# A change to a kernel

A Trainium2 kernel in raw Bass. Each change is traced through the code before it is run; then its result is given, and at the end why.

## The inputs

From the reference program:

~~~python
kernel_name = 'mk_decoder_postln_d2_seqx_r8_7b1a79'
~~~

The reference program's inputs, by name, type and shape:

~~~text
x: float32 [32, 128, 128]
ctx_1024: float32 [32, 77, 128]
fside_Bx16xSxS2_0: float32 [32, 16, 128, 77]
fside_SxS2_0: float32 [128, 77]
mask_BxS2_bf0: bool [32, 77]
L0_attn_wq: float32 [128, 128]
L0_attn_wk: float32 [128, 128]
L0_attn_wv: float32 [128, 128]
L0_attn_wo: float32 [128, 128]
L0_xattn_Wq1: float32 [8, 128, 16]
L0_xattn_Wk1: float32 [8, 128, 16]
L0_xattn_Wv1: float32 [8, 128, 16]
L0_xattn_Wo1: float32 [128, 128]
L0_xattn_Wq2: float32 [8, 128, 16]
L0_xattn_Wk2: float32 [8, 128, 16]
L0_xattn_Wv2: float32 [8, 128, 16]
L0_xattn_Wo2: float32 [128, 128]
L0_xattn_E1: float32 [64, 128]
L0_xattn_D1: float32 [128, 64]
L0_xattn_E2: float32 [64, 128]
L0_xattn_D2: float32 [128, 64]
L0_xattn_g1: float32 [128]
L0_xattn_b1: float32 [128]
L0_xattn_g2: float32 [128]
L0_xattn_b2: float32 [128]
L0_xattn_g3: float32 [128]
L0_xattn_b3: float32 [128]
L0_ffn_router_w: float32 [8, 128]
L0_ffn_router_bias: float32 [8]
L0_ffn_sw1: float32 [128, 256]
L0_ffn_sw3: float32 [128, 256]
L0_ffn_sw2: float32 [256, 128]
L0_ffn_ew1: float32 [8, 128, 128]
L0_ffn_ew2: float32 [8, 128, 128]
L1_attn_ln_w: float32 [128]
L1_attn_ln_b: float32 [128]
L1_attn_W_in: float32 [128, 512]
L1_attn_conv_w: float32 [256, 1, 4]
L1_attn_conv_b: float32 [256]
L1_attn_W_xproj: float32 [256, 40]
L1_attn_W_dt: float32 [8, 256]
L1_attn_b_dt: float32 [256]
L1_attn_A_log: float32 [256, 16]
L1_attn_D_param: float32 [256]
L1_attn_W_out: float32 [256, 128]
L1_xattn_Wq: float32 [128, 128]
L1_xattn_bq: float32 [128]
L1_xattn_Wk: float32 [128, 128]
L1_xattn_bk: float32 [128]
L1_xattn_Wv: float32 [128, 128]
L1_xattn_bv: float32 [128]
L1_xattn_Wo: float32 [128, 128]
L1_xattn_bo: float32 [128]
L1_ffn_gate_W: float32 [8, 128]
L1_ffn_W_gate: float32 [8, 512, 128]
L1_ffn_W_up: float32 [8, 512, 128]
L1_ffn_W_down: float32 [8, 128, 512]
~~~

## The kernel

This version passes the check below. Parts that the changes do not touch are left out, as marked.

~~~python
from contextlib import ExitStack
import concourse.bass as bass
import numpy as np
from concourse import mybir
F32 = mybir.dt.float32
BF16 = mybir.dt.bfloat16
ALU = mybir.AluOpType
ACT = mybir.ActivationFunctionType
AX_X = mybir.AxisListType.X
P = 128
B = 32
D = 128
GB = 4
NG = B // GB
# ... lines 15 to 19 left out
class Core:
# ... lines 21 to 26 left out
    def sems(self, prefix, names):
        made = {n: self.nc.alloc_semaphore(name=prefix + n) for n in names.split()}
        self.phase += made.values()
# ... lines 30 to 35 left out
def group(c, g):
    return c.X[:, bass.ds(g * GB, GB), :]
# ... lines 38 to 64 left out
def pipeline(eng, slot, shift, n, setup, early, prepare, step, end):
    def body(g, par, left):
        for i in range(shift, n):
            step(g, par, i, left)
            for name, stage in prepare.items():
                if left and slot[name] == i:
                    stage(g + 1, 1 - par)
            for name, stage in early.items():
                if left == 2 and slot[name] == i:
                    stage(g + 2, par)
        for i in range(shift):
            if left:
                step(g + 1, 1 - par, i, left)
            for name, stage in end.items():
                if slot[name] == i:
                    stage(g, par)
    setup()
    for stages, g in ((early, 0), (prepare, 0), (early, 1)):
        for stage in stages.values():
# ... lines 84 to 86 left out
    with eng.Fori(0, NG // 2 - 1) as k:
# ... lines 88 to 91 left out
def attention(c, tag, cross, W, wsem, wcount, xsem=None, loads=None):
# ... lines 93 to 96 left out
    UN = 2 * GB
    VB = HG * (32 + DH)
    SCALE = DH ** -0.5
    s = c.sems(tag, "xs xTp xT kp rot q k bd vp v z s_ready mx ma d e sm rr ex rTp ptp pt o_ready oT yp yr y2 xw cs cTp cT am rc amg " + LN_SEMS)
# ... lines 101 to 119 left out
    Y = sb("Y", [P, GB, D])
# ... lines 121 to 130 left out
    def bank(i, rows=P, n=512):
        return PS[0:rows, i, 0:n]
# ... lines 133 to 136 left out
    def schedule(eng, prelude, body):
        prelude()
        with eng.Fori(0, NG // 2 - 1) as i:
# ... lines 140 to 143 left out
    with nc.Block() as block:
        @block.sync
        def _(sp):
            if loads is not None:
                loads(sp)
            if cross:
                sp.dma_start(Cs[:, :, :], c.dram["ctx"][:, 0:GB, :]).then_inc(s["cs"], 16)
                with sp.Fori(1, NG) as g:
# ... lines 152 to 154 left out
        def _(pool):
            def rows(g):
                nc.gpsimd.tensor_copy(Xs[:, :, :], group(c, g)).then_inc(s["xs"], 1)
            def keys(g, par):
                if cross:
                    nc.gpsimd.tensor_tensor(am[:, par], padr[:, bass.ds(g * GB, GB), :], am8[:, :].rearrange("p (o k) -> p o k", o=1).to_broadcast([P, GB, S2]), ALU.add).then_inc(s["amg"], 1)
                    pool.wait_ge(s["k"], g + 1)
                else:
                    pool.wait_ge(s["rot"], g * 4 + 2)
                    nc.gpsimd.tensor_tensor(flat(kT[:, :, :]), R[:, 0, :], R[:, 1, :], ALU.add).then_inc(s["k"], 1)
                    pool.wait_ge(s["k"], g + 1)
                for j in range(HG):
                    nc.gpsimd.tensor_tensor(flat(BD[:, par, j]), flat(kT[:, :, :]), W["hmask"][:, j:j + 1].to_broadcast([D, GB * KL]), ALU.mult).then_inc(s["bd"], 1)
                if not cross:
                    pool.wait_ge(s["rot"], g * 4 + 4)
                    nc.gpsimd.tensor_tensor(QM[:, par, :], R[:, 2, :], R[:, 3, :], ALU.add).then_inc(s["q"], 1)
            def prelude():
# ... lines 172 to 176 left out
                rows(0)
                pool.wait_ge(wsem, wcount)
# ... lines 179 to 183 left out
                keys(0, 0)
# ... lines 185 to 187 left out
                rows(1)
            def body(g, par, left):
                if left:
                    if left == 2:
                        pool.wait_ge(s["xTp"], g + 2)
                        rows(g + 2)
                    keys(g + 1, 1 - par)
                if cross:
                    nc.gpsimd.tensor_tensor(XB[:, :, :], group(c, g), W["bo"][:, :].rearrange("p (o d) -> p o d", o=1).to_broadcast([P, GB, D]), ALU.add).then_inc(s["y2"], 1)
# ... lines 197 to 202 left out
        def _(act):
            def exps(g, u):
                act.wait_ge(s["d"], g * UN + u + 1)
                nc.scalar.activation(E[:, u % 2], DD[:, u % 2], ACT.Exp, scale=SCALE).then_inc(s["e"], 1)
# ... lines 207 to 209 left out
            def values(g, par):
                act.wait_ge(s["vp"], g + 1)
                nc.scalar.copy(V[:, par].rearrange("p m (j c) -> p m j c", c=32 + DH)[:, :, :, 0:DH], bank(AUX).rearrange("p (m j d) -> p m j d", j=HG, d=DH)).then_inc(s["v"], 1)
            def context(g):
                act.wait_ge(s["cTp"], g + 1)
                nc.scalar.copy(flat(cT[:, :, :]), bank(AUX, D, GB * S2)).then_inc(s["cT"], 1)
            def keys(g):
                act.wait_ge(s["kp"], g * 2 + 1)
                act.wait_ge(s["bd"], g * HG)
                nc.scalar.activation(flat(kT[:, :, :]), bank(AUX, D, GB * S2), ACT.Identity, bias=W["bk"][:, 0:1]).then_inc(s["k"], 1)
            def queries(g, par):
                act.wait_ge(s["kp"], g * 2 + 2)
                for gp in range(4):
                    ins = nc.scalar.activation(QM[:, par, gp, :], bank(AUX), ACT.Identity, scale=W["gmask"][:, gp:gp + 1], bias=bqm[:, gp:gp + 1])
                ins.then_inc(s["q"], 1)
# ... lines 225 to 227 left out
            def slot(g, u, left):
# ... lines 229 to 231 left out
                if u + 1 < UN or left:
                    act.wait_ge(s["sm"], g * UN + u)
                    exps(g + (u + 1) // UN, (u + 1) % UN)
            def prelude():
                act.wait_ge(wsem, wcount)
# ... lines 237 to 239 left out
                if cross:
                    context(0)
                    act.wait_ge(s["am"], 3)
                    first_keys()
                    queries(0, 0)
                else:
                    values(0, 0)
                exps(0, 0)
                act.wait_ge(s["ptp"], 1)
                nc.scalar.copy(PT[:, 0], PS[0:KL, 4:6, :].rearrange("p i (h q) -> p (i h) q", q=P)).then_inc(s["pt"], 1)
                exps(0, 1)
                x_transposed(1)
            def body(g, par, left):
                for u in range(1, UN):
                    slot(g, u, left)
                    if left:
                        if cross:
                            if u == 1:
                                context(g + 1)
                            if u == 2:
                                keys(g + 1)
                            if u == 3:
                                queries(g + 1, 1 - par)
                        elif u == 6:
                            values(g + 1, 1 - par)
# ... lines 265 to 272 left out
        def _(dve):
            def less_max(g, par, u):
                hf, b = u % 2, u // 2
                at = g * UN + u + 1
# ... lines 277 to 279 left out
                dve.wait_ge(s["s_ready"], at)
                if not (isinstance(g, int) and g == 0 and u < 2):
                    dve.wait_ge(s["e"], at - 2)
                if cross:
# ... lines 284 to 287 left out
                    dve.wait_ge(s["ma"], at)
                    nc.vector.tensor_reduce(m, d, AX_X, ALU.max).then_inc(s["mx"], 1)
                    dve.wait_ge(s["mx"], at)
                    nc.vector.tensor_tensor(d, d, mb, ALU.subtract).then_inc(s["d"], 1)
                else:
                    nc.vector.tensor_reduce(m, units(hf), AX_X, ALU.max).then_inc(s["mx"], 1)
                    dve.wait_ge(s["mx"], at)
                    nc.vector.tensor_tensor(d, units(hf), mb, ALU.subtract).then_inc(s["d"], 1)
            def sums(g, u):
                dve.wait_ge(s["e"], g * UN + u + 1)
                nc.vector.tensor_reduce(sm[:, u * HU:(u + 1) * HU], E[:, u % 2], AX_X, ALU.add).then_inc(s["sm"], 1)
# ... lines 299 to 303 left out
            def values(g, par):
                dve.wait_ge(s["vp"], g + 1)
                for b in range(GB):
                    ins = nc.vector.tensor_tensor(V[:, par, 4 * b:4 * b + 4].rearrange("p m (j c) -> p m j c", c=32 + DH)[:, :, :, 0:DH],
                                                  PS[0:KL, AUX, b * D:(b + 1) * D].rearrange("p (m j d) -> p m j d", j=HG, d=DH),
                                                  W["bv"][0:KL, :].rearrange("p (m j d) -> p m j d", j=HG, d=DH), ALU.add)
                ins.then_inc(s["v"], 1)
            def prelude():
                dve.wait_ge(wsem, wcount)
# ... lines 313 to 316 left out
                if cross:
                    values(0, 0)
# ... lines 319 to 321 left out
                less_max(0, 0, 0)
                less_max(0, 0, 1)
                sums(0, 0)
                less_max(0, 0, 2)
                sums(0, 1)
                if not cross:
                    rotate(1, 0)
            def body(g, par, left):
                for u in range(2, UN):
                    if u + 1 < UN:
                        less_max(g, par, u + 1)
                        sums(g, u)
                    else:
                        sums(g, u)
                        dve.wait_ge(s["sm"], g * UN + UN)
                        nc.vector.reciprocal(rr[:, :], sm[:, :]).then_inc(s["rr"], 1)
                        if left:
                            less_max(g + 1, 1 - par, 0)
                    if left:
                        if cross:
                            if u == 4:
                                values(g + 1, 1 - par)
# ... lines 344 to 348 left out
                if left:
                    less_max(g + 1, 1 - par, 1)
                    dve.wait_ge(s["rr"], g + 1)
                    sums(g + 1, 0)
                dve.wait_ge(s["yp"], g + 1)
                if cross:
                    dve.wait_ge(s["y2"], g + 1)
                nc.vector.tensor_tensor(flat(Y[:, :, :]), bank(AUX), flat(XB[:, :, :] if cross else group(c, g)), ALU.add).then_inc(s["yr"], 1)
                dve.wait_ge(s["yr"], g + 1)
                ln_stats(dve, nc, Y, ln, s, g + 1)
                if left:
                    less_max(g + 1, 1 - par, 2)
                    sums(g + 1, 1)
                    if left == 2 and not cross:
                        rotate(g + 2, 0)
                ln_apply(dve, nc, group(c, g), Y, ln, s, g + 1, s["xw"])
            schedule(dve, prelude, body)
        @block.tensor
        def _(pe):
# ... lines 368 to 422 left out
            def outputs(g, par, u):
                hf, b = u % 2, u // 2
                pe.wait_ge(s["pt"], g * UN + u + 1)
                if u == 0:
                    pe.wait_ge(s["v"], g + 1)
                for h in [i % 2 * HG + i // 2 for i in range(HU)]:
                    gp, j = 2 * hf + h // HG, h % HG
                    ins = nc.tensor.matmul(PS[32 * gp:32 * gp + 32, OUT, b * P:(b + 1) * P], V[:, par, b * 4 + gp, 32 * j:32 * j + 32], PT[:, u % 2, h, :],
                                           start=(j == 0), stop=(j == HG - 1))
                ins.then_inc(s["o_ready"], 1)
            def prelude():
                pe.wait_ge(wsem, wcount)
# ... lines 435 to 444 left out
                outputs(0, 0, 0)
                transpose_x(1)
            def body(g, par, left):
                for u in range(1, UN):
# ... lines 449 to 473 left out
                    outputs(g, par, u)
# ... lines 475 to 482 left out
                if left:
                    outputs(g + 1, 1 - par, 0)
# ... lines 485 to 490 left out
def linear_attention_block(c, W, wsem, wcount, out):
# ... lines 492 to 496 left out
    LANES = 2
    NI = NG // LANES
# ... lines 499 to 503 left out
    class Lane:
        def __init__(self, i):
            sb = lambda n, sh, dt=F32: c.sb(f"x{i}_" + n, sh, dt, ctx)
            self.i = i
            self.s = c.sems(f"x{i}_", "ys cs cTp cT yTp yT q kv vs mx d e sm rc pk pq a bda sTp sT bm tt o y2 n b "
                            "d1 hs d2 x " + LN_SEMS)
            self.Y = sb("Y", [P, GB, D])
            self.Y2 = sb("Y2", [P, GB, D])
            self.YT = sb("YT", [D, T])
            self.Cs = sb("Cs", [S2, GB, D])
            self.cT = sb("cT", [D, GB, S2])
            self.DD = sb("DD", [P, 2, GB, D])
            self.E = sb("E", [P, 2, GB, D])
            self.mx = sb("mx", [P, 2, GB * H])
            self.sm = sb("sm", [P, 2, GB * H])
            self.V = sb("V", [P, GB, D])
            self.BDA = sb("BDA", [D, GB, D])
            self.sT = sb("sT", [D, T])
            self.TT = sb("TT", [P, 2, GB * 4, W16])
            self.hs = sb("hs", [HID, T])
            self.ln = {k: (v if k in ("half", "eps") else sb("ln_" + k, v.shape)) for k, v in c.ln.items()}
        def bank(self, k, r=P):
            return PS[0:r, 4 * self.i + k, :]
        def part(self, k, r, b, n=D):
            return PS[r, 4 * self.i + k, b * n:(b + 1) * n]
# ... lines 529 to 540 stand in the diff
            for L in lanes:
                sp.dma_start(L.Cs[:, :, :], c.dram["ctx"][:, L.i * GB:(L.i + 1) * GB, :]).then_inc(L.s["cs"], 16)
            with sp.Fori(1, NI) as g:
                for L in lanes:
                    sp.wait_ge(L.s["cTp"], g)
                    sp.dma_start(L.Cs[:, :, :], c.dram["ctx"][:, bass.ds((g * LANES + L.i) * GB, GB), :]).then_inc(L.s["cs"], 16)
        @block.gpsimd
        def _(pool):
            def keys(k):
                def stage(L, g):
                    K = KL[k]
                    pool.wait_ge(L.s["rc"], g * 2 + k)
                    nc.gpsimd.tensor_tensor(heads(L.DD[0:K, 1]), heads(L.E[0:K, 1]), each(L.sm[0:K, 1, :], K), ALU.mult).then_inc(L.s["pk"], 1)
                return stage
            def rstd(k):
                def stage(L, g):
                    ln_rstd(pool, nc, L.ln, L.s, g * 4 + k)
                return stage
            def setup():
# ... lines 560 to 576 stand in the diff
                act.wait_ge(wsem, wcount)
                act.wait_ge(wp, 2)
                nc.scalar.copy(M[:, :, :], PS[:, 0, 0:2 * D].rearrange("p (i d) -> p i d", i=2)).then_inc(ws, 1)
            def context(L, g):
                act.wait_ge(L.s["cTp"], g + 1)
                nc.scalar.copy(flat(L.cT[:, :, :]), L.bank(2)[:, 0:GB * S2]).then_inc(L.s["cT"], 1)
            def y_transposed(k):
                def stage(L, g):
                    act.wait_ge(L.s["yTp"], g * 3 + k)
                    if k < 3:
                        nc.scalar.copy(L.YT[:, :].rearrange("p (b w a) -> p b w a", b=GB, w=W8), L.bank(3).rearrange("p (b a w) -> p b w a", b=GB, w=W8)).then_inc(L.s["yT"], 1)
                    else:
                        nc.scalar.copy(L.YT[:, :], L.bank(3)).then_inc(L.s["yT"], 1)
                return stage
            def values(k):
                def stage(L, g):
                    act.wait_ge(L.s["kv"], g * 2 + k)
                    nc.scalar.copy(flat(L.V[0:KL[k], :, :]), L.bank(2, KL[k])).then_inc(L.s["vs"], 1)
                return stage
            def exps(k, i):
                def stage(L, g):
                    n = P if i == 0 else KL[k]
                    act.wait_ge(L.s["d"], g * 4 + (2 * k + i - 1))
                    nc.scalar.activation(flat(L.E[0:n, i]), flat(L.DD[0:n, i]), ACT.Exp, scale=DH ** -0.25).then_inc(L.s["e"], 1)
                return stage
            def softmax_transposed(k):
                def stage(L, g):
                    act.wait_ge(L.s["sTp"], g * 2 + k)
                    nc.scalar.copy(L.sT[:, :], L.bank(3)).then_inc(L.s["sT"], 1)
                return stage
            def hidden(L, g):
# ... lines 608 to 614 stand in the diff
                def stage(L, g):
                    n = P if i == 0 else KL[k]
                    at = g * 4 + (2 * k + i - 1)
                    src = L.bank(i, n).rearrange("p (m d) -> p m d", d=DH)
                    dve.wait_ge(L.s["q" if i == 0 else "kv"], g * 2 + k)
                    nc.vector.tensor_reduce(L.mx[0:n, i, :], src, AX_X, ALU.max).then_inc(L.s["mx"], 1)
                    dve.wait_ge(L.s["mx"], at)
                    nc.vector.tensor_tensor(heads(L.DD[0:n, i]), src, each(L.mx[0:n, i, :], n), ALU.subtract).then_inc(L.s["d"], 1)
                return stage
            def sums(k):
                def stage(L, g):
                    K = KL[k]
                    for i, n in ((0, P), (1, K)):
                        dve.wait_ge(L.s["e"], g * 4 + (2 * k + i - 1))
                        nc.vector.tensor_reduce(L.mx[0:n, i, :], heads(L.E[0:n, i]), AX_X, ALU.add).then_inc(L.s["sm"], 1)
                    dve.wait_ge(L.s["sm"], g * 4 + 2 * k)
                    if K < P:
                        nc.vector.reciprocal(L.sm[:, 0, :], L.mx[:, 0, :])
                    nc.vector.reciprocal(L.sm[0:K, 1, :] if K < P else L.sm[:, :, :], L.mx[0:K, 1, :] if K < P else L.mx[:, :, :]).then_inc(L.s["rc"], 1)
                    dve.wait_ge(L.s["rc"], g * 2 + k)
                    nc.vector.tensor_tensor(heads(L.DD[:, 0]), heads(L.E[:, 0]), each(L.sm[:, 0, :], P), ALU.mult).then_inc(L.s["pq"], 1)
                return stage
            def diagonal(k):
                def stage(L, g):
                    dve.wait_ge(L.s["a"], g * 2 + k)
                    nc.vector.tensor_tensor(L.BDA[:, :, :], bd(L.bank(2)), row(W["bdm"][:, :]), ALU.mult).then_inc(L.s["bda"], 1)
                return stage
            def reshape(k):
                def stage(L, g):
                    dve.wait_ge(L.s["bm"], g * 2 + k)
                    nc.vector.transpose(L.TT[:, :, :, :].rearrange("p w m a -> p m w a"), L.bank(0).rearrange("p (m w a) -> p m w a", w=2, a=W16)).then_inc(L.s["tt"], 1)
                return stage
            def residual(k, done, bk):
                def stage(L, g):
                    dve.wait_ge(L.s[done], g * (1 if k == 3 else 2) + (1 if k == 3 else k))
                    nc.vector.tensor_tensor(flat(L.Y2[:, :, :]), L.bank(bk), flat(L.Y[:, :, :]), ALU.add).then_inc(L.s["y2"], 1)
                    dve.wait_ge(L.s["y2"], g * 4 + k)
                    ln_stats(dve, nc, L.Y2, L.ln, L.s, g * 4 + k)
                return stage
            def post_norm(k):
                def stage(L, g):
                    dve.wait_ge(L.s["mv"], g * 4 + k)
                    for b in range(GB):
                        ins = nc.vector.scalar_tensor_tensor(L.Y2[:, b, :], L.Y2[:, b, :], L.ln["mv"][:, b, 0:1], W[f"g{k}"][:, :], ALU.subtract, ALU.mult)
                    ins.then_inc(L.s["n"], 1)
                    dve.wait_ge(L.s["n"], g * 3 + k)
                    dve.wait_ge(L.s["rs"], g * 4 + k)
                    for b in range(GB):
                        ins = nc.vector.scalar_tensor_tensor(L.Y[:, b, :], L.Y2[:, b, :], L.ln["rs"][:, b:b + 1], W[f"b{k}"][:, :], ALU.mult, ALU.add)
                    ins.then_inc(L.s["b"], 1)
                return stage
            def outer_sum(L, g):
                dve.wait_ge(L.s["b"], g * 3 + 3)
                nc.vector.tensor_tensor(L.Y2[:, :, :], L.Y[:, :, :], group(c, g * LANES + L.i), ALU.add).then_inc(L.s["y2"], 1)
                dve.wait_ge(L.s["y2"], g * 4 + 4)
                ln_stats(dve, nc, L.Y2, L.ln, L.s, g * 4 + 4)
# ... lines 671 to 677 stand in the diff
                for b in range(GB):
                    ins = nc.tensor.transpose(L.part(k, slice(0, P), b, rows), src[0:rows, b, :], c.identf[0:rows, 0:rows])
                ins.then_inc(L.s[done], 1)
            def context(L, g):
                pe.wait_ge(L.s["cs"], g * 16 + 16)
                transposes(L, 2, L.Cs, "cTp", S2)
            def y_transposed(k):
                def stage(L, g):
                    if k == 1:
                        pe.wait_ge(L.s["ys"], g + 1)
                    else:
                        pe.wait_ge(L.s["b"], g * 3 + (k - 1))
                    transposes(L, 3, L.Y, "yTp")
                return stage
            def queries(k):
                def stage(L, g):
                    pe.wait_ge(L.s["yT"], g * 3 + k)
                    for b in range(GB):
                        q = L.part(0, slice(0, P), b)
                        ins = nc.tensor.matmul(q, L.YT[:, b * P:(b + 1) * P], W[f"wq{k}"][:, :], start=True, stop=k == 2)
                        if k == 1:
                            ins = nc.tensor.matmul(q, c.identb[:, :], W["qmask"][:, :], start=False, stop=True)
                    ins.then_inc(L.s["q"], 1)
                return stage
            def keys_values(k):
                def stage(L, g):
                    pe.wait_ge(L.s["cT"], g + 1)
                    for i in (0, 1):
                        for b in range(GB):
                            src = L.YT[:, b * P:(b + 1) * P] if k == 1 else L.cT[:, b, :]
                            ins = nc.tensor.matmul(L.part(1 + i, slice(0, KL[k]), b), src, W[f"wkv{k}"][:, i, :], start=True, stop=True)
                    ins.then_inc(L.s["kv"], 1)
                return stage
            def softmax_transposed(k):
                def stage(L, g):
                    pe.wait_ge(L.s["pq"], g * 2 + k)
                    transposes(L, 3, L.DD[:, 0], "sTp")
                return stage
            def products(k):
                def stage(L, g):
                    K = KL[k]
                    pe.wait_ge(L.s["pk"], g * 2 + k)
                    pe.wait_ge(L.s["vs"], g * 2 + k)
                    for b in range(GB):
                        ins = nc.tensor.matmul(L.part(2, slice(0, P), b), L.DD[0:K, 1, b, :], L.V[0:K, b, :], start=True, stop=True)
                    ins.then_inc(L.s["a"], 1)
                return stage
            def outputs(k):
                def stage(L, g):
                    pe.wait_ge(L.s["sT"], g * 2 + k)
                    pe.wait_ge(L.s["bda"], g * 2 + k)
                    for b in range(GB):
                        ins = nc.tensor.matmul(L.part(0, slice(0, P), b), L.sT[:, b * P:(b + 1) * P], L.BDA[:, b, :], start=True, stop=True)
                    ins.then_inc(L.s["bm"], 1)
                return stage
            def projection(k):
                def stage(L, g):
                    pe.wait_ge(L.s["tt"], g * 2 + k)
                    for b in range(GB):
                        for hl in (0, 1):
                            for w in (0, 1):
                                rows = L.TT[:, w, 4 * b:4 * b + 4, :].rearrange("p f a -> p (f a)")
                                ins = nc.tensor.matmul(L.part(1, slice(64 * hl, 64 * hl + 64), b), rows, W[f"wo{k}"][:, hl, w, :],
                                                       start=(w == 0), stop=(w == 1))
                    ins.then_inc(L.s["o"], 1)
                return stage
            def setup():
                pe.wait_ge(wsem, wcount)
                for i in (1, 2):
                    nc.tensor.matmul(PS[:, 0, (i - 1) * D:i * D], W[f"e{i}"][:, :], W[f"d{i}"][:, :], start=True, stop=True).then_inc(wp, 1)
                pe.wait_ge(ws, 1)
            def hidden(L, g):
                pe.wait_ge(L.s["yT"], g * 3 + 3)
                nc.tensor.matmul(L.bank(1), M[:, 0, :], L.YT[:, :], start=True, stop=True).then_inc(L.s["d1"], 1)
            def mlp_output(L, g):
                pe.wait_ge(L.s["hs"], g + 1)
                for b in range(GB):
# ... lines 755 to 761 stand in the diff
    n = sel.shape[1]
    idx = t["idx"][:, :].rearrange("p (o e) -> p o e", o=1).to_broadcast([P, n, 8])
    bc = lambda ap: ap.rearrange("p (n o) -> p n o", o=1).to_broadcast([P, n, 8])
    at = 0
    def step(ins):
        nonlocal at
        at += 1
        ins.then_inc(s["t"], 1)
        dve.wait_ge(s["t"], base + at)
    for src, oh in ((sel, t["oh1"]), (t["sel2"][:, :, :], t["oh2"])):
        step(nc.vector.tensor_reduce(t["m"][:, :], src, AX_X, ALU.max))
        step(nc.vector.tensor_tensor(t["key"][:, :, :], src, bc(t["m"][:, :]), ALU.is_equal))
        step(nc.vector.tensor_tensor(t["key"][:, :, :], t["key"][:, :, :], idx, ALU.mult))
        step(nc.vector.tensor_reduce(t["m"][:, :], t["key"][:, :, :], AX_X, ALU.max))
        step(nc.vector.tensor_tensor(oh[:, :, :], t["key"][:, :, :], bc(t["m"][:, :]), ALU.is_equal))
        if oh is t["oh1"]:
            step(nc.vector.scalar_tensor_tensor(t["sel2"][:, :, :], oh[:, :, :], -BIG, src, ALU.mult, ALU.add))
TOP2 = 11
def routed_ffn(c, W, wsem, wcount, out):
    nc, X, PS = c.nc, c.X, c.PS
    NE, SC = 8, 2
    SH = 2
    SLOT = {"stats": 0, "rstd": 0, "norm": 1, "gate": 2, "other": 2, "product": 2, "activate": 3, "route1": 3, "route2": 5, "route3": 6, "route4": 6,
            "shared": 6, "start": 7, "x_T": 5, "x_copy": 7, "rows": 6}
# ... lines 786 to 796 left out
    for n in ("key", "sel2", "oh1", "oh2", "ss"):
# ... lines 798 to 806 left out
    def first(g, e):
        return isinstance(g, int) and g == 0 and e < 2
    with nc.Block() as block:
        @block.gpsimd
        def _(pool):
            def rows(g, par):
                if not isinstance(g, int) or g > 0:
                    pool.wait_ge(s["xTp"], g)
                nc.gpsimd.tensor_copy(Xs[:, :, :], group(c, g)).then_inc(s["xs"], 1)
            def rstd(g, par):
                ln_rstd(pool, nc, ln, s, g + 1)
            pipeline(pool, SLOT, SH, NE, lambda: None, {"rows": rows}, {}, lambda g, par, e, left: None, {"rstd": rstd})
        @block.scalar
        def _(act):
# ... lines 821 to 828 left out
            def step(g, par, e, left):
                act.wait_ge(s["ep"], g * NE + e + 1)
                if not first(g, e):
                    act.wait_ge(s["ey"], g * NE + e - 1)
                nc.scalar.activation(G[:, e % 2, :], bank(6 + e % 2), ACT.Gelu).then_inc(s["ge"], 1)
            pipeline(act, SLOT, SH, NE, lambda: act.wait_ge(wsem, wcount), {"x_copy": x_copy}, {"activate": activate}, step, {})
        @block.vector
        def _(dve):
            def route(part):
                def stage(g, par):
                    base = {1: 0, 2: 3, 3: 3 + TOP2, 4: 3 + TOP2 + 6}[part]
                    k = base
# ... lines 841 to 852 left out
                    if part == 3:
                        step(nc.vector.tensor_tensor(t["key"][:, :, :], t["oh1"][:, :, :], t["oh2"][:, :, :], ALU.add))
                        step(nc.vector.tensor_tensor(t["ss"][:, :, :], t["key"][:, :, :], sc[:, :, :], ALU.mult))
# ... lines 856 to 859 left out
                    if part == 4:
# ... lines 861 to 863 left out
                        step(nc.vector.tensor_tensor(t["key"][:, :, :], t["key"][:, :, :], bc(den[:, 3, :]), ALU.mult))
                        step(nc.vector.tensor_tensor(comb[:, par], t["ss"][:, :, :], t["key"][:, :, :], ALU.add))
# ... lines 866 to 871 left out
            def start(g, par):
                dve.wait_ge(s["y0"], g + 1)
                nc.vector.tensor_tensor(flat(Acc[:, par]), bank(2), flat(group(c, g)), ALU.add).then_inc(s["acc0"], 1)
# ... lines 875 to 883 left out
            def norm(g, par):
                ln_apply(dve, nc, group(c, g), Acc[:, par], ln, s, g + 1, s["x"])
            pipeline(dve, SLOT, SH, NE, lambda: dve.wait_ge(wsem, wcount), {},
# ... lines 887 to 889 left out
        def _(pe):
# ... lines 891 to 918 left out
            def hidden(g, par, e):
                if not first(g, e):
                    pe.wait_ge(s["ge"], g * NE + e - 1)
                nc.tensor.matmul(bank(6 + e % 2), W["ew1"][:, e, :], xT[:, par, :], start=True, stop=True).then_inc(s["ep"], 1)
            def step(g, par, e, left):
                if isinstance(g, int) and g == 0 and e == 0:
                    hidden(0, 0, 0)
                    hidden(0, 0, 1)
                pe.wait_ge(s["ge"], g * NE + e + 1)
                if not first(g, e):
# ... lines 929 to 932 left out
                if e + 2 < NE:
                    hidden(g, par, e + 2)
                elif left:
                    hidden(g + 1, 1 - par, e + 2 - NE)
            pipeline(pe, SLOT, SH, NE, lambda: pe.wait_ge(wsem, wcount), {"x_T": transpose}, {"gate": gate, "other": other, "shared": shared}, step, {})
    c.end_phase(ctx)
PHASES[3] = routed_ffn
def state_space(c, W, wsem, wcount, out):
    nc, X, PS = c.nc, c.X, c.PS
    CH, NS, DC = 2, 16, 4
    NI = NS * CH
    ND = 4
    SH = 8
    s = c.sems("m_", "A cw wc xp0 z0 nm n xnp xnT xpc z zc sz u dtp dtr bcp hi r sp dv ab e w l t m dt du "
                     "B C dA dBu h Cs hC yacc y1 y2 yp r2 x " + LN_SEMS + " ist imv ilv irs")
# ... lines 948 to 960 left out
    L = sb("L", [P, CH, T])
# ... lines 962 to 970 left out
    ln, iln = c.ln, {k: (c.sb("m_i" + k, v.shape, F32, ctx) if k not in ("half", "eps") else v) for k, v in c.ln.items()}
# ... lines 972 to 974 left out
    SLOT = {"gated": 3, "output": 0, "residual": 5, "rstd": 4, "norm": 7, "project_z": 8, "z_copy": 14, "project_x": 10, "silus": 17, "dt_b_c": 15,
            "parts": 21, "rest": 19, "middle": 20, "last": 20, "dt": 18, "dt_bias": 24, "one_more": 23, "logs": 26,
            "rounding": 23, "softplus": 25, "inputs": 26, "inner_stats": 11, "inner_rstd": 12, "inner_norm": 18, "xn_T": 23, "xn_copy": 28}
    def first(g, i, depth):
        return isinstance(g, int) and g == 0 and i < depth
    with nc.Block() as block:
        @block.sync
        def _(sp):
            sp.dma_start(Wc[:, :, :], c.dram["w4_cwr"]).then_inc(s["cw"], 16)
        @block.gpsimd
        def _(pool):
            def setup():
                nc.gpsimd.memset(nm[:, 2, :], -1.0)
                nc.gpsimd.memset(xnT[:, :, 0:DC - 1], 0.0).then_inc(s["xp0"], 1)
                nc.gpsimd.memset(dA[:, :, :, 0:1], 0.0).then_inc(s["z0"], 1)
                pool.wait_ge(wsem, wcount)
                pool.wait_ge(s["xp0"], 1)
                pool.wait_ge(s["cw"], 16)
                nc.gpsimd.tensor_tensor(Wc[:, :, :], Wc[:, :, :], W["win"][:, 0:CH * P].rearrange("p (o e) -> p o e", o=1).to_broadcast([D, DC, CH * P]), ALU.mult).then_inc(s["wc"], 1)
# ... lines 994 to 1004 left out
            def step(g, par, i, left):
                n = i // CH
                pool.wait_ge(s["h"], g * NI + i + 1)
                pool.wait_ge(s["Cs"], g * NS + n + 1)
                if not first(g, i, ND):
                    pool.wait_ge(s["yacc"], g * NI + i - ND + 1)
# ... lines 1011 to 1013 left out
            pipeline(pool, SLOT, SH, NI, setup, {"inner_rstd": inner_norm}, {"inputs": inputs}, step, {"rstd": norm})
        @block.scalar
        def _(act):
            def setup():
                act.wait_ge(wsem, wcount)
                act.wait_ge(s["xp0"], 1)
                act.wait_ge(s["z0"], 1)
                nc.scalar.activation(A[:, :, :], W["alog"][:, :, :], ACT.Exp).then_inc(s["A"], 1)
                act.wait_ge(s["A"], 1)
                nc.scalar.activation(A[:, :, :], A[:, :, :], ACT.Copy, scale=-1.0).then_inc(s["A"], 1)
                act.wait_ge(s["A"], 2)
# ... lines 1025 to 1059 left out
            def step(g, par, i, left):
# ... lines 1061 to 1063 left out
                if not first(g, i, ND):
                    act.wait_ge(s["h"], g * NI + i - ND + 1)
                nc.scalar.activation(dA[:, i % ND, :, 1:P], bl(DT[:, par, ch, :])[:, :, 1:P], ACT.Exp, scale=A[:, ch, n:n + 1]).then_inc(s["dA"], 1)
                if ch == 1:
                    act.wait_ge(s["C"], g * NS + n + 1)
                    if not first(g, n, ND):
                        act.wait_ge(s["hC"], g * NI + CH * (n - ND + 1))
                    nc.scalar.copy(Cs[:, n % ND, :], bank(3)).then_inc(s["Cs"], 1)
            pipeline(act, SLOT, SH, NI, setup, {"inner_norm": inner_norm, "xn_copy": normalised}, {"z_copy": z_copied, "silus": silus, "parts": parts, "dt_bias": step_sizes, "logs": logs}, step, {})
        @block.vector
        def _(dve):
            def setup():
                dve.wait_ge(wsem, wcount)
                dve.wait_ge(s["xp0"], 1)
                dve.wait_ge(s["z0"], 1)
            def stats(g, par):
                ln_stats(dve, nc, group(c, g), iln, si, g + 1)
# ... lines 1081 to 1087 left out
            def last(g, par):
# ... lines 1089 to 1104 left out
            def step(g, par, i, left):
# ... lines 1106 to 1108 left out
                if ch == 0:
                    dve.wait_ge(s["B"], g * NS + n + 1)
                    if not first(g, n, 1):
                        dve.wait_ge(s["h"], g * NI + i - 1)
                u = 4 if ch == 0 else 1 + n % 2
                nc.vector.tensor_tensor(bank(u), bank(1 + n % 2), DU[:, par, ch, :], ALU.mult).then_inc(s["dBu"], 1)
                dve.wait_ge(s["dBu"], g * NI + i + 1)
                dve.wait_ge(s["dA"], g * NI + i + 1)
                if not first(g, i, ND):
                    dve.wait_ge(s["hC"], g * NI + i - ND + 1)
                nc.vector.tensor_tensor_scan(hst[:, i % ND, :], dA[:, i % ND].rearrange("p b l -> p (b l)"), bank(u), 0.0, ALU.mult, ALU.add).then_inc(s["h"], 1)
            def gated(g, par):
                dve.wait_ge(s["yacc"], g * NI + NI)
# ... lines 1122 to 1124 left out
                nc.vector.tensor_tensor(YG[:, :, :], YG[:, :, :], SZ[:, par], ALU.mult).then_inc(s["y2"], 1)
            def residual(g, par):
                dve.wait_ge(s["yp"], g + 1)
                nc.vector.scalar_tensor_tensor(flat(Xn[:, :, :]), flat(group(c, g)), 2.0, bank(7), ALU.mult, ALU.add).then_inc(s["r2"], 1)
                dve.wait_ge(s["r2"], g + 1)
                ln_stats(dve, nc, Xn, ln, s, g + 1)
            def norm(g, par):
                ln_apply(dve, nc, group(c, g), Xn, ln, s, g + 1, s["x"])
            pipeline(dve, SLOT, SH, NI, setup, {"inner_stats": stats},
                     {"rest": rest, "middle": middle, "last": last, "one_more": one_more, "rounding": rounding, "softplus": softplus}, step,
                     {"gated": gated, "residual": residual, "norm": norm})
        @block.tensor
        def _(pe):
            def setup():
                pe.wait_ge(wsem, wcount)
                pe.wait_ge(s["wc"], 1)
# ... lines 1141 to 1171 left out
            def spread_b(g, par, n):
                if n == 0:
                    pe.wait_ge(s["sp"], g * 3 + 3)
                if not first(g, n, 2):
                    pe.wait_ge(s["h"], g * NI + CH * (n - 1))
                nc.tensor.matmul(bank(1 + n % 2), W["sel"][:, n:n + 1].to_broadcast([96, P]), hi[:, par, :], start=True, stop=True).then_inc(s["B"], 1)
            def spread_c(g, par, n):
                if n == 0:
                    pe.wait_ge(s["sp"], g * 3 + 3)
                if not first(g, n, 1):
                    pe.wait_ge(s["Cs"], g * NS + n)
                nc.tensor.matmul(bank(3), W["sel"][:, NS + n:NS + n + 1].to_broadcast([96, P]), hi[:, par, :], start=True, stop=True).then_inc(s["C"], 1)
            def step(g, par, i, left):
# ... lines 1185 to 1200 left out
                pe.wait_ge(s["hC"], g * NI + i + 1)
                nc.tensor.matmul(bank(5 + ch), c.identf[:, :], hC[:, i % ND, :], start=(n == 0), stop=(n == NS - 1)).then_inc(s["yacc"], 1)
            def output(g, par):
                pe.wait_ge(s["y2"], g + 1)
# ... lines 1205 to 1208 left out
            pipeline(pe, SLOT, SH, NI, setup, {"xn_T": transposed}, {"project_z": project_z, "project_x": project_x, "dt_b_c": dt_b_c, "dt": step_sizes}, step,
# ... lines 1210 to 1212 left out
def context_attention(c, W, wsem, wcount, out):
    attention(c, "k_", True, W, wsem, wcount)
PHASES[5] = context_attention
def sinkhorn_ffn(c, W, wsem, wcount, out):
    nc, X, PS = c.nc, c.X, c.PS
    NE, F, ITERS, SK_EPS = 8, 512, 20, 0.05
# ... lines 1219 to 1221 left out
    RB = 4
# ... lines 1223 to 1231 left out
    gs = list(c.sems("e_", " ".join(f"g{i}" for i in range(RB))).values())
    ys = list(c.sems("e_", " ".join(f"y{i}" for i in range(RB))).values())
    yl = list(c.sems("e_", " ".join(f"l{i}" for i in range(RB))).values())
# ... lines 1235 to 1243 left out
    for n, (sh, dt) in late_weights().items():
        W[n] = sb("w_" + n, sh, dt)
    for n in ("key", "sel2", "oh1", "oh2"):
# ... lines 1247 to 1270 left out
    rows = lambda ap: ap.rearrange("p (b o) -> p b o", o=1).to_broadcast([P, B, NE])
# ... lines 1272 to 1277 left out
    with nc.Block() as block:
        @block.sync
        def _(sp):
# ... lines 1281 to 1283 left out
            for n in late_weights():
                full = tuple(slice(None) for _ in W[n].shape)
                sp.dma_start(W[n][full], c.dram[f"w6_{n}"]).then_inc(s["we" if n in ("wg", "wu", "wd") else "wl"], 16)
            for i in range(NT - RB, NT):
                sp.wait_ge(ys[i % RB], landed(i))
# ... lines 1289 to 1296 left out
            for g in range(NG):
# ... lines 1298 to 1300 left out
                sp.dma_start(out[g * GB:(g + 1) * GB, :, :].rearrange("b p d -> p b d"), group(c, g)).then_inc(s["out"], 16)
            sp.wait_ge(s["out"], 16 * NG)
        @block.gpsimd
        def _(pool):
# ... lines 1305 to 1309 left out
            def scatter(i):
                pool.wait_ge(s["yc"], i + 1)
                nc.gpsimd.indirect_dma_start(out=YD[:, :], out_offset=bass.IndirectOffsetOnAxis(ap=ids[:, i:i + 1], axis=0),
                                             in_=Yo[:, i % RB, :], in_offset=None).then_inc(ys[i % RB], 16)
# ... lines 1314 to 1324 left out
        def _(act):
            act.wait_ge(wsem, wcount)
# ... lines 1327 to 1361 left out
        def _(dve):
            dve.wait_ge(wsem, wcount)
# ... lines 1364 to 1400 left out
            at = 0
            def step(ins):
                nonlocal at
                at += 1
                ins.then_inc(s["v"], 1)
                dve.wait_ge(s["v"], at)
# ... lines 1407 to 1449 left out
            def y_copy(i):
                dve.wait_ge(s["y"], i + 1)
                if i >= RB:
                    dve.wait_ge(ys[i % RB], landed(i - RB))
                nc.vector.tensor_copy(Yo[:, i % RB, :], PS[:, YB, 0:D]).then_inc(s["yc"], 1)
            for i in range(NT + 3):
# ... lines 1456 to 1459 left out
                if 0 <= i - 3 < NT:
                    y_copy(i - 3)
            for g in range(NG):
# ... lines 1463 to 1474 left out
                ln_apply(dve, nc, group(c, g), Acc[:, g % 2], ln, sl, g + 1, s["x"])
        @block.tensor
        def _(pe):
            pe.wait_ge(wsem, wcount)
# ... lines 1479 to 1555 left out
def plan_weights():
    return {
        1: {"wq": [D, D], "wqp": [D, D], "wk": [D, D], "wkp": [D, D], "wv": [D, D], "wo": [D, D],
            "cos": [D, P], "sin": [D, P], "hmask": [D, 4], "cmask": ([P, P], BF16)},
        2: {"wq1": [D, D], "wkv1": [D, 2, D], "wo1": [D, 2, 2, D], "wq2": [D, D], "wkv2": [D, 2, D], "wo2": [D, 2, 2, D],
            "e1": [64, D], "d1": [64, D], "e2": [64, D], "d2": [64, D], "bdm": [D, D], "qmask": ([P, D], BF16),
# ... lines 1562 to 1572 left out
def program(nc, dram, out):
    ctx = ExitStack()
    with ctx:
# ... lines 1576 to 1582 left out
        rows = P * (2 * B + 4)
        c.XD, c.YD = (nc.dram_tensor(n, (rows, D), F32).ap() for n in ("token_rows", "expert_rows"))
        plan = {ph: ws for ph, ws in plan_weights().items() if ph <= UPTO}
        Ws, sem, count = {}, {}, {}
        for ph, ws in plan.items():
            Ws[ph] = {}
            for n, sh in ws.items():
                sh, dt = sh if isinstance(sh, tuple) else (sh, F32)
                Ws[ph][n] = c.sb(f"w{ph}_{n}", sh, dt)
# ... lines 1592 to 1596 left out
        def load(sp, ph):
            for n, t in Ws[ph].items():
                full = tuple(slice(None) for _ in t.shape)
                sp.dma_start(t[full], dram[f"w{ph}_{n}"]).then_inc(sem[ph], 16)
# ... lines 1601 to 1604 left out
        with nc.Block() as block:
            @block.sync
            def _(sp):
# ... lines 1608 to 1612 left out
            def _(dve):
# ... lines 1614 to 1619 left out
        if UPTO < 6:
            s_out = c.sem("stored")
            with nc.Block() as block:
                @block.sync
                def _(sp):
                    sp.dma_start(out.rearrange("b p d -> p b d"), c.X[:, :, :]).then_inc(s_out, 16)
                    sp.wait_ge(s_out, 16)
def layout(a):
# ... lines 1628 to 1645 left out
    order = np.array([4 * (i % 2) + i // 2 for i in range(8)])
    head = lambda m: m[order].transpose(1, 0, 2).reshape(D, D)
    for k in (1, 2):
        w[f"w2_wq{k}"] = head(a[f"L0_xattn_Wq{k}"])
        w[f"w2_wkv{k}"] = np.stack([head(a[f"L0_xattn_Wk{k}"]), head(a[f"L0_xattn_Wv{k}"])], 1)
        wo = a[f"L0_xattn_Wo{k}"].T.reshape(4, 2, 16, D)
# ... lines 1652 to 1655 left out
        w[f"w2_wo{k}"] = z.reshape(D, 2, 2, D)
# ... lines 1657 to 1667 left out
    w["w3_sw2"] = a["L0_ffn_sw2"].reshape(2, P, D).transpose(1, 0, 2)
    w["w3_ew1"], w["w3_ew2"] = a["L0_ffn_ew1"].transpose(1, 0, 2), a["L0_ffn_ew2"].transpose(1, 0, 2)
    ch = lambda m: m.reshape(2, P, -1).transpose(1, 0, 2)
# ... lines 1671 to 1686 left out
    w["w6_wd"] = a["L1_ffn_W_down"].transpose(2, 0, 1).reshape(4, P, 8, D).transpose(1, 2, 0, 3).reshape(P, 32, D)
# ... lines 1688 to 1692 left out
def kernel(**inputs):
    import concourse.bacc as _bacc
    from concourse.bass_utils import run_bass_kernel_spmd as _run
    a = {k: np.asarray(v) for k, v in inputs.items()}
    lay = layout(a)
    need = ["x", "ctx", "identf", "identb"] + [f"w{ph}_{n}" for ph, ws in plan_weights().items() for n in ws] + ["w4_cwr"] + [f"w6_{n}" for n in late_weights()]
# ... lines 1699 to 1708 left out
~~~

## The check

Each version is built for the chip and then run in the instruction-level simulator with its race detector on. The run must end, and the outputs must be finite and agree with the reference within bounds. A version can fail by a data race, a semaphore race, a deadlock, NaN or inf, wrong values, a read of memory that it has not written, or a refusal by the build. The simulator fills memory that was never written with NaN and refuses most reads of bytes that still belong to an earlier tile.

## Change 1, to the kernel above

~~~diff
--- before.py
+++ after.py
@@ -529,12 +529,17 @@
     lanes = [Lane(i) for i in range(LANES)]
     wp, ws = c.sems("x_", "wp ws").values()
     M = c.sb("x_M", [D, 2, HID], F32, ctx)
-    def run(eng, setup, stages):
+    def weave(first, second):
+        order = sorted([(i / len(first), 0, i) for i in range(len(first))] + [(i / len(second), 1, i) for i in range(len(second))])
+        for _, which, i in order:
+            (first, second)[which][i]()
+    def run(setup, first, second):
         setup()
-        with eng.Fori(0, NI) as g:
-            for stage in stages:
-                for L in lanes:
-                    stage(L, g)
+        at = lambda stages, lane, g: [lambda stage=stage: stage(lanes[lane], g) for stage in stages]
+        weave(at(first, 0, 0), [])
+        for g in range(NI):
+            weave(at(second, 0, g), at(first, 1, g))
+            weave(at(first, 0, g + 1) if g + 1 < NI else [], at(second, 1, g))
     with nc.Block() as block:
         @block.sync
         def _(sp):
@@ -560,17 +565,10 @@
                 for L in lanes:
                     nc.gpsimd.tensor_copy(L.Y[:, :, :], X[:, L.i * GB:(L.i + 1) * GB, :]).then_inc(L.s["ys"], 1)
             def rows(L, g):
-                pool.wait_ge(L.s["y2"], g * 4 + 4)
-                nc.gpsimd.tensor_copy(L.Y[:, :, :], group(c, g * LANES + (L.i + LANES))).then_inc(L.s["ys"], 1)
-            stages = [keys(1), rstd(1), keys(2), rstd(2), rstd(3)]
-            setup()
-            with pool.Fori(0, NI - 1) as g:
-                for stage in stages + [rows, rstd(4)]:
-                    for L in lanes:
-                        stage(L, g)
-            for stage in stages + [rstd(4)]:
-                for L in lanes:
-                    stage(L, NI - 1)
+                if g + 1 < NI:
+                    pool.wait_ge(L.s["y2"], g * 4 + 4)
+                    nc.gpsimd.tensor_copy(L.Y[:, :, :], group(c, (g + 1) * LANES + L.i)).then_inc(L.s["ys"], 1)
+            run(setup, [keys(1), rstd(1)], [keys(2), rstd(2), rstd(3), rows, rstd(4)])
         @block.scalar
         def _(act):
             def setup():
@@ -608,7 +606,7 @@
                 act.wait_ge(L.s["d1"], g + 1)
                 nc.scalar.activation(L.hs[:, :], L.bank(1), ACT.Silu).then_inc(L.s["hs"], 1)
             attend = lambda k: [y_transposed(k), exps(k, 0), exps(k, 1), values(k), softmax_transposed(k)]
-            run(act, setup, [context] + attend(1) + attend(2) + [y_transposed(3), hidden])
+            run(setup, [context] + attend(1), attend(2) + [y_transposed(3), hidden])
         @block.vector
         def _(dve):
             def less_max(k, i):
@@ -671,7 +669,7 @@
             def outer_norm(L, g):
                 ln_apply(dve, nc, group(c, g * LANES + L.i), L.Y2, L.ln, L.s, g * 4 + 4, L.s["x"])
             attend = lambda k: [less_max(k, 0), less_max(k, 1), sums(k), diagonal(k), reshape(k), residual(k, "o", 1), post_norm(k)]
-            run(dve, lambda: dve.wait_ge(wsem, wcount), attend(1) + attend(2) + [residual(3, "d2", 3), post_norm(3), outer_sum, outer_norm])
+            run(lambda: dve.wait_ge(wsem, wcount), attend(1), attend(2) + [residual(3, "d2", 3), post_norm(3), outer_sum, outer_norm])
         @block.tensor
         def _(pe):
             def transposes(L, k, src, done, rows=P):
@@ -755,7 +753,7 @@
                     ins = nc.tensor.matmul(L.part(3, slice(0, P), b), L.hs[:, b * P:(b + 1) * P], M[:, 1, :], start=True, stop=True)
                 ins.then_inc(L.s["d2"], 1)
             attend = lambda k: [y_transposed(k), queries(k), keys_values(k), softmax_transposed(k), products(k), outputs(k), projection(k)]
-            run(pe, setup, [context] + attend(1) + attend(2) + [y_transposed(3), hidden, mlp_output])
+            run(setup, [context] + attend(1), attend(2) + [y_transposed(3), hidden, mlp_output])
     c.end_phase(ctx)
 PHASES[2] = linear_attention_block
 def top2(dve, nc, sel, t, s, base):
~~~

### Trace

**1. The diff, hunk by hunk.**
- Hunk 1: `run` loses its `eng` argument and its `Fori`. `weave` merges two stage lists by key `(i / len, which, i)`. Lane 0 `first` of g=0 runs alone, then each g does `weave(second of lane 0, first of lane 1)` and `weave(first of lane 0 for g+1, second of lane 1)`.
- Hunk 2 (pool): `rows` is guarded by `g + 1 < NI` and reads `group(c, (g + 1) * LANES + L.i)`. The lists are `[keys(1), rstd(1)]` and `[keys(2), rstd(2), rstd(3), rows, rstd(4)]`.
- Hunk 3 (act): `first` has 6 stages, `second` has 7.
- Hunk 4 (dve): `first` has 7 stages, `second` has 7 + 4 = 11.
- Hunk 5 (pe): `first` has 1 + 7 = 8 stages, `second` has 7 + 3 = 10.
- No buffer, bank or semaphore is added. NG = 8, so NI = 4.

**2. Does each lane keep its own order on each engine?** Within a list the key grows with i, and `first` of a lane always precedes its `second`. Pool per lane is keys1, rstd1, keys2, rstd2, rstd3, rows, rstd4, as before. Waits are on `L.s[...]`, buffers are on `L`, and banks are `4 * self.i + k`: lane 0 has 0..3 and lane 1 has 4..7. The order within a lane is unchanged.

**3. `rows` indices.** Old: `g * LANES + (L.i + LANES)`; new: `(g + 1) * LANES + L.i`, the same number. For g=0, lane 1 it is group 3; for g=3 it is skipped. `outer_norm` writes group `g * LANES + L.i`, a different group, so the copy reads rows not yet rewritten. The wait `y2 >= g*4+4` still stands before Y is overwritten.

**4. Sync queue.** It waits `cTp >= g` for lane 0, then lane 1, then the next g. PE runs `context` as lane 0 g0, lane 1 g0, lane 0 g1, lane 1 g1. The two orders agree, so `cs` reaches 32 for lane 0 before its second context needs it.

**5. Opening part.** `setup()` on PE writes bank 0, act copies it, and PE waits `ws`. Then `weave(at(first, 0, 0), [])` runs lane 0 alone. With an empty second list, `len(second)` is never a divisor. A single lane in its old order goes through: post_norm(1) brings lane 0 to b=1, with q=1, kv=1 and pq=1.

**6. Can two engines meet the lanes in opposed orders?** The ratios differ by engine, so the first weave (S = lane 0 second, F = lane 1 first, g=0) must be written out.

PE keys: S at i/10, F at i/8.
S yT2 (0), F context (0), S queries2 (.1), F yT1 (.125), S keys_values2 (.2), F queries1 (.25), S softmax_transposed2 (.3), F keys_values1 (.375), S products2 (.4), ...

DVE keys: S at i/11, F at i/7.
S less_max(2,0) (0), F less_max(1,0) (0), S less_max(2,1) (.091), F less_max(1,1) (.143), S sums2 (.182), S diagonal2 (.273), F sums1 (.286), ...

Act keys: S at i/7, F at i/6.
S yT2, F context, S exps(2,0) (.143), F yT1 (.167), S exps(2,1) (.286), F exps(1,0) (.333), S values2 (.429), F exps(1,1) (.5), ...

**7. Run it.**
- PE S yT2: lane 0 `b >= 1` holds; yTp=2. Act copies it, yT=2.
- PE F context: lane 1 `cs >= 16`; act copies, cT=1.
- PE S queries2: lane 0 q=2. DVE S less_max(2,0) waits `q >= 2` and passes; lane 0 d reaches 3. Act S exps(2,0) passes.
- PE F yT1: lane 1 `ys >= 1` from pool setup. Act F yT1 passes.
- PE S keys_values2: lane 0 kv=2.
- PE F queries1: lane 1 q=1. DVE F less_max(1,0) passes; lane 1 d=1.
- DVE S less_max(2,1) waits lane 0 `kv >= 2` and passes; d=4. Act goes through S exps(2,1), F exps(1,0) and S values2, then F exps(1,1) waits for lane 1 `d >= 2`.
- PE now stands at S softmax_transposed2: `pe.wait_ge(L.s["pq"], g * 2 + k)`, that is lane 0 pq >= 2, and pq is 1.
- DVE now stands at F less_max(1,1): `dve.wait_ge(L.s["q" if i == 0 else "kv"], g * 2 + k)`, that is lane 1 kv >= 1, and kv is 0.

**8. Who could release either?** Lane 0 pq is raised only by the last line of `sums(2)`, `.then_inc(L.s["pq"], 1)` on DVE, which stands behind F less_max(1,1) (.182 against .143). Lane 1 kv is raised only in `keys_values(1)`, `ins.then_inc(L.s["kv"], 1)` on PE, which stands behind S softmax_transposed2 (.375 against .3). PE's early pull of weight loads cannot help: a sequencer wait stands in front, and the Trainium skill's tensor engine page says that matmuls stay in program order. The cycle is closed: PE waits for DVE, DVE waits for PE.

**9. Could timing avoid it?** Both orders are fixed in Python and both waits are on counts whose only sources lie behind them. No schedule avoids the stop. Pool meanwhile sits at S keys2 on lane 0 `rc >= 2`, raised by the same blocked sums2; act is behind lane 1's blocked subtraction. Neither holds a needed increment.

**10. Remaining places.** In this weave pool puts F rstd1 (.5) after S rstd3 (.4), while DVE puts S residual3 (.636) before F residual1 (.714) and F post1 (.857) after S post3 (.727), so that pair agrees. The second weave is never reached. No operand changed its engine or memory. Bodies of `ln_stats`, `ln_rstd` and `ln_apply` are left out, but they are not involved before the stop.

**11. Weighing.** Lane-local data order and indices hold, so no race or wrong value is expected earlier. The PE/DVE cycle in the first weave of phase 2, g=0, is certain on every schedule. The forecast is a deadlock.

Verdict before the run: it deadlocks (chance of passing: 3 in 100).

### Result

The version deadlocked.

~~~text
DeadlockException: Deadlock detected!
simulate(): machine quiescent with 76 timeline(s) still parked — deadlock:
  core 0 I-19930: parked on SemWait { wait: SyncWait { sync_type: semaphore, id: 111, ant_name: Some("x0_cTp"), wait_mode: sem_ge_reg, wait_value: None, wait_reg: Some("SP_SP___fori_2032_i_snap_2035") }, receive_overhead_ns: 0 }
  core 0 I-2070: parked on SemWait { wait: SyncWait { sync_type: semaphore, id: 122, ant_name: Some("x0_rc"), wait_mode: sem_ge_imm, wait_value: Some(2), wait_reg: None }, receive_overhead_ns: 35 }
[cut]
~~~

## Trying a fix

Steps 6 to 8 found this PE/DVE cycle. Step 9 places Pool at `x0_rc` >= 2, the immediate wait of I-2070; I-19930 is SP waiting for `x0_cTp`. The message is cut before any PE or DVE line. All engines need one shared stage order.

~~~diff
--- before.py
+++ after.py
@@ -531,10 +531,12 @@
     M = c.sb("x_M", [D, 2, HID], F32, ctx)
     def weave(first, second):
-        order = sorted([(i / len(first), 0, i) for i in range(len(first))] + [(i / len(second), 1, i) for i in range(len(second))])
+        order = sorted([(k / 16, 0, i) for i, (k, _) in enumerate(first)] + [(k / 27, 1, i) for i, (k, _) in enumerate(second)])
         for _, which, i in order:
-            (first, second)[which][i]()
-    def run(setup, first, second):
+            (first, second)[which][i][1]()
+    def run(setup, first, first_ranks, second, second_ranks):
         setup()
-        at = lambda stages, lane, g: [lambda stage=stage: stage(lanes[lane], g) for stage in stages]
+        assert len(first) == len(first_ranks) and len(second) == len(second_ranks)
+        first, second = list(zip(first_ranks, first)), list(zip(second_ranks, second))
+        at = lambda stages, lane, g: [(k, lambda stage=stage: stage(lanes[lane], g)) for k, stage in stages]
         weave(at(first, 0, 0), [])
         for g in range(NI):
@@ -569,5 +571,5 @@
                     pool.wait_ge(L.s["y2"], g * 4 + 4)
                     nc.gpsimd.tensor_copy(L.Y[:, :, :], group(c, (g + 1) * LANES + L.i)).then_inc(L.s["ys"], 1)
-            run(setup, [keys(1), rstd(1)], [keys(2), rstd(2), rstd(3), rows, rstd(4)])
+            run(setup, [keys(1), rstd(1)], [7, 14], [keys(2), rstd(2), rstd(3), rows, rstd(4)], [7, 14, 22, 25, 25])
         @block.scalar
         def _(act):
@@ -607,5 +609,6 @@
                 nc.scalar.activation(L.hs[:, :], L.bank(1), ACT.Silu).then_inc(L.s["hs"], 1)
             attend = lambda k: [y_transposed(k), exps(k, 0), exps(k, 1), values(k), softmax_transposed(k)]
-            run(setup, [context] + attend(1), attend(2) + [y_transposed(3), hidden])
+            ranks = [1, 4, 5, 5, 8]
+            run(setup, [context] + attend(1), [1] + ranks, attend(2) + [y_transposed(3), hidden], ranks + [17, 19])
         @block.vector
         def _(dve):
@@ -670,5 +673,6 @@
                 ln_apply(dve, nc, group(c, g * LANES + L.i), L.Y2, L.ln, L.s, g * 4 + 4, L.s["x"])
             attend = lambda k: [less_max(k, 0), less_max(k, 1), sums(k), diagonal(k), reshape(k), residual(k, "o", 1), post_norm(k)]
-            run(lambda: dve.wait_ge(wsem, wcount), attend(1), attend(2) + [residual(3, "d2", 3), post_norm(3), outer_sum, outer_norm])
+            ranks = [3, 4, 6, 9, 11, 13, 15]
+            run(lambda: dve.wait_ge(wsem, wcount), attend(1), ranks, attend(2) + [residual(3, "d2", 3), post_norm(3), outer_sum, outer_norm], ranks + [21, 23, 24, 26])
         @block.tensor
         def _(pe):
@@ -754,5 +758,6 @@
                 ins.then_inc(L.s["d2"], 1)
             attend = lambda k: [y_transposed(k), queries(k), keys_values(k), softmax_transposed(k), products(k), outputs(k), projection(k)]
-            run(setup, [context] + attend(1), attend(2) + [y_transposed(3), hidden, mlp_output])
+            ranks = [0, 2, 2, 7, 8, 10, 12]
+            run(setup, [context] + attend(1), [0] + ranks, attend(2) + [y_transposed(3), hidden, mlp_output], ranks + [16, 18, 20])
     c.end_phase(ctx)
 PHASES[2] = linear_attention_block
~~~

Every printed wait has its producer at a lower shared rank, or earlier on the same engine or in an earlier weave. Constant divisors 16 and 27 make all engines merge the lanes alike, so no cycle remains. Order within each lane, counts and memory stay unchanged. The risk is a race or wait in left-out layer-norm bodies that the deadlock hid; lane-local buffers and banks make that unlikely. Chance of passing: 90 in 100.

The patched version passed the check.

The run confirms that the patched version ends with correct outputs in the simulator; it was not run on a chip. The patch cures the fault and keeps the weave, with fixed ranks in place of spacing by list length. The spread is uneven where lane 0's `second` meets lane 1's `first`: ranks up to 26 are divided by 16 and ranks up to 15 by 27, so lane 0's stages from rank 9 on come after all of lane 1's. The order is still common to all engines. The forecast's "Every printed wait has its producer at a lower shared rank" is too wide: the `cs` wait is met by SP's own DMAs, which have no rank. The ranks around `mv` and `rs` rest on left-out layer-norm bodies.

## Why change 1 failed

Each engine runs its queue in order, so the merged orders are free of a cycle when one order common to all engines puts every increment before the wait that needs it. The rule comes from the code. Before the change, every engine looped over its stages and ran lane 0 and then lane 1 at each, which kept such an order. The Trainium skill's page on hangs lists unsatisfiable semaphore waits as a cause, so a chip would hang too (not run).

The trace in hindsight. The forecast was right. Steps 6 to 8 decided it: the written-out keys and the two waits, `pq` at 1 against 2 and `kv` at 0 against 1. Recounting the fractions for 10 and 8, 11 and 7, and 7 and 6 stages gives the same orders. One clause is false: step 10 says that `ln_stats`, `ln_rstd` and `ln_apply` are not involved before the stop. Lane 0's opening part runs `residual(1)` and `rstd(1)`, which call `ln_stats` and `ln_rstd`; only `ln_apply` comes later. The forecast does not turn on it, because the lane keeps its old order there.

Step 5 relied on the left-out bodies of `ln_stats` and `ln_rstd` for that opening part. The patched version's pass agrees with steps 2 to 4, since it keeps each lane's own order, the `rows` indices and the SP queue as the change left them.

To carry over. When two streams of stages are interleaved separately on each in-order engine, write out the merged order per engine and check that every cross-engine wait has its increment earlier in one order common to all; spacing by each engine's own list length does not guarantee that.
